# A change to a kernel

A Trainium2 kernel in raw Bass. Each change is traced through the code before it is run; then its result is given, and at the end why.

## The inputs

From the reference program:

~~~python
kernel_name = 'mk_audio_tower_d1_tok_audfeat512_r4_9cf363'
~~~

The reference program's inputs, by name, type and shape:

~~~text
x: float32 [64, 750, 2]
L0_tok_W: float32 [256, 128]
L0_tok_b: float32 [128]
L0_tok_gamma: float32 [128]
L0_tok_beta: float32 [128]
L0_attn_in_proj_w: float32 [384, 128]
L0_attn_in_proj_b: float32 [384]
L0_attn_out_proj_w: float32 [128, 128]
L0_attn_out_proj_b: float32 [128]
L0_attn_t: float32 [8]
L0_ffn_router_w: float32 [16, 128]
L0_ffn_gate_w: float32 [16, 128, 256]
L0_ffn_up_w: float32 [16, 128, 256]
L0_ffn_down_w: float32 [16, 256, 128]
~~~

## The kernel

This version passes the check below. Parts that the changes do not touch are left out, as marked.

~~~python
from contextlib import ExitStack
import numpy as np
import concourse.bass as bass
from concourse import mybir
F32 = mybir.dt.float32
U32 = mybir.dt.uint32
I32 = mybir.dt.int32
ALU = mybir.AluOpType
ACT = mybir.ActivationFunctionType
AX_X = mybir.AxisListType.X
P = 128
B = 64
S = 10
T = S // 2
D = 128
H = 8
DH = D // H
E = 16
F = 256
TOPK = 2
TOK = B * S
CHUNKS = S + 1
WROW = 2 * F + F
MAXB = TOK // P
NOV = (TOK * TOPK - E) // P
BLK = E + 1
ROWS = E * TOK
ROW = D + 3
TAIL = 4
NBUF = 4
FILL = 10
EPS_TOK = 1e-3
EPS_LN = 1e-5
FAR = -1e30
EARLY = 3
C_ID = 0
C_TRI = C_ID + P
C_ONE = C_TRI + P
C_HEAD = C_ONE + P
C_IOTA = C_HEAD + (2 * S - 1) * H
C_EBASE = C_IOTA + E
C_PAR = C_EBASE + E
C_DIST = C_PAR + P
C_THR = C_DIST + T * S
C_BLK = C_THR + MAXB - 1
C_DST = C_BLK + NOV
C_TOK = C_DST + TOPK * T
C_WQKV = C_TOK + T
C_WOUT = C_WQKV + 3 * D
C_WROUTE = C_WOUT + D
C_BQKV = C_WROUTE + E
C_END = C_BQKV + 3
# ... lines 53 to 70 left out
def audio_tower(nc, first, rows_d, gb, t_head, table, toks, expert_w, out):
    with ExitStack() as ctx:
        def sb(name, shape, dt=F32):
            return ctx.enter_context(nc.sbuf_tensor(name, shape, dt))
        def sem(name):
            return ctx.enter_context(nc.semaphore(name))
        ps = ctx.enter_context(nc.psum_tensor("ps", [P, 8, 512], F32))
# ... lines 78 to 82 left out
        zeros = sb("zeros", [P, P])
        gbo = sb("gbo", [P, 3, D])
        headT = sb("headT", [2, H])
        cst = sb("cst", [P, C_END])
# ... lines 87 to 101 left out
        bias = sb("bias", [2, T, S * H])
        prod = sb("prod", [P, T, S * P])
        sT = sb("sT", [S * H, T, P])
        mx = sb("mx", [P, 2, H])
        sc = sb("sc", [P, 2, S * H])
        ex = sb("ex", [P, 2, S * H])
        den = sb("den", [P, 2, H])
        rden = sb("rden", [P, 2, H])
        pn = sb("pn", [P, 2, S * H])
        v = sb("v", [P, S * D])
        prodv = sb("prodv", [P, T, S * D])
        oT = sb("oT", [P, T, P])
        h2 = sb("h2", [P, T, D])
        pay = sb("pay", [P, TOPK, T, ROW])
        x2T = sb("x2T", [P, T, P])
        top = sb("top", [P, T, 8])
        topi = sb("topi", [P, T, 8], U32)
        oh = sb("oh", [P, T, TOPK, E])
        mask = sb("mask", [P, T, E])
        cum = sb("cum", [P, T, E])
        chosen = sb("chosen", [1, E])
        ed = sb("ed", [P, T])
        ed1 = sb("ed1", [P, T])
        spick = sb("spick", [P, T, TOPK, E])
        slot = sb("slot", [P, T, TOPK], U32)
        ovm = sb("ovm", [1, E, MAXB - 1])
# ... lines 128 to 151 left out
        disp = nc.dram_tensor("disp", [ROWS, ROW], F32).ap()
        ybuf = nc.dram_tensor("ybuf", [TOPK * TOK, D], F32).ap()
# ... lines 154 to 159 left out
        zeros_set = sem("zeros_set")
# ... lines 161 to 167 left out
        h_ready = sem("h_ready")
        hb_ready = sem("hb_ready")
        xn_ready = sem("xn_ready")
# ... lines 171 to 177 left out
        v_ready = sem("v_ready")
# ... lines 179 to 183 left out
        scores_ps = sem("scores_ps")
        sub_ready = sem("sub_ready")
        exp_ready = sem("exp_ready")
        pn_ready = sem("pn_ready")
        pv_dve = sem("pv_dve")
        pv_pool = sem("pv_pool")
        o_ps = sem("o_ps")
        oT_ready = sem("oT_ready")
        a_ps = sem("a_ps")
# ... lines 193 to 196 left out
        x2_ready = sem("x2_ready")
        h2_ready = sem("h2_ready")
        x2T_ps = sem("x2T_ps")
        x2T_ready = sem("x2T_ready")
        lg_ps = sem("lg_ps")
        top_ready = sem("top_ready")
        ed_ready = sem("ed_ready")
        mask_ready = sem("mask_ready")
        rank_ps = sem("rank_ps")
        cnt_ps = sem("cnt_ps")
        slot_ready = sem("slot_ready")
# ... lines 208 to 231 left out
        ident = cst[:, C_ID:C_ID + P]
        outW = cst[:, C_WOUT:C_WOUT + D]
        routeW = cst[:, C_WROUTE:C_WROUTE + E]
        KEYS, QUERIES, VALUES = 0, 6, 3
        SCORES = (0, 1, 3, 4, 5)
        HEADS, ROUTE = 2, 6
        IDLE = 5
        FREED = 7
        QUAD = 32
        FIRST_HALF = 3
        KEY_ORDER = (0, 4, 1, 8, 5, 2, 9, 6, 3, 7)
        SPLIT = EARLY * P
        GATE, ROWS_T, RESULT = (0, 1, 3, 4), 5, (7, 2)
        FIRST_ROWS = (5, 7, 2)
        HALVES = ((0, 3), (3, T))
        ON_POOL = (1, 3, 4)
        def weighed(engine, i):
            before = sum(n < i for n in ON_POOL)
            if i in ON_POOL:
                engine.wait_ge(pv_pool, before + 1)
            else:
                engine.wait_ge(pv_dve, i + 1 - before)
        SENT_Y = BLK - TAIL
        def products(engine, i, a=0, b=S):
            q = ps[:, QUERIES, i * P:(i + 1) * P] if i < EARLY else qT[:, i * P - SPLIT:(i + 1) * P - SPLIT]
            return engine.tensor_tensor(
                prod[:, i, a * P:b * P].rearrange("p (k r b) -> p k r b", k=b - a, r=2),
                q.rearrange("p (r b) -> p r b", r=2).unsqueeze(1).broadcast_to([P, b - a, 2, B]),
                kT[:, a * B:b * B].rearrange("p (k b) -> p k b", k=b - a).unsqueeze(2)
                .broadcast_to([P, b - a, 2, B]), ALU.mult)
        def filled(t):
            return cst[:, C_EBASE:C_EBASE + E] if t == 0 else cum[:, t - 1, :]
        def weighted_values(engine, i):
            return engine.tensor_tensor(
                prodv[:, i, :].rearrange("p (n d) -> p n d", d=DH),
                v[:, :].rearrange("p (n d) -> p n d", d=DH),
                pn[:, i % 2, :].unsqueeze(2).broadcast_to([P, S * H, DH]), ALU.mult)
        def twice(t):
            return (xnT[:, 2 * t:2 * t + 2, :, :],
                    ps[:, t, P:2 * P].rearrange("p (r b) -> p r b", r=2).unsqueeze(2).broadcast_to([P, 2, 2, B]))
        def stream_ps(t):
            return ps[:, SCORES[t], 3 * P:3 * P + D]
        OVER_ROWS = 3
        def combined(t):
            return ps[:, (6, 1)[t // 4], (t % 4) * D:(t % 4 + 1) * D]
        block = ctx.enter_context(nc.Block())
        @block.sync
        def _(sp):
            sp.dma_start(xw[:, :], first).then_inc(in_first, 16)
            sp.dma_start(headT[:, :], t_head.partition_broadcast(2)).then_inc(in_head, 16)
            sp.wait_ge(s_blank, 2)
            sp.wait_ge(in_table, 16)
            sp.dma_start(disp.rearrange("(p n r) c -> p n (r c)", p=P, r=FILL),
                         blank[:, :, :].rearrange("p r c -> p (r c)").unsqueeze(1)
                         .broadcast_to([P, ROWS // P // FILL, FILL * ROW])).then_inc(s_filled, 16)
            for g in range(0, E, NBUF):
                sp.dma_start(expW[:, g * WROW:(g + NBUF) * WROW],
                             expert_w[:, g * WROW:(g + NBUF) * WROW]).then_inc(in_expert, 16)
            sp.dma_start(iota[:, :], toks.partition_broadcast(P)).then_inc(in_toks, 16)
            sp.wait_ge(zeros_set, 1)
            sp.dma_start(ybuf.rearrange("(p n) c -> p n c", p=P),
                         zeros[:, :].unsqueeze(1).broadcast_to([P, TOPK * T, D])).then_inc(y_clear, 16)
            sp.wait_ge(s_disp, 16 * T * TOPK)
            for u in range(NBUF):
                sp.dma_start(xs[:, u, :], disp[u * TOK:u * TOK + P, :]).then_inc(xs_in[u], 16)
            with sp.Fori(1, E // NBUF) as g:
                for u in range(NBUF):
                    row = sp.snap((g * NBUF + u) * TOK)
                    sp.wait_ge(xs_used, g * NBUF + (u - NBUF + 1))
                    sp.dma_start(xs[:, u, :], disp[bass.ds(row, P), :]).then_inc(xs_in[u], 16)
            sp.wait_ge(ctl_ready, 1)
            owner = sp.snap(sp.value_load(ctl[0:1, 1:2], min_val=0, max_val=E - 1) * WROW)
            sp.dma_start(expW[:, E * WROW:], expert_w[:, bass.ds(owner, WROW)]).then_inc(in_owner, 16)
            n_over = sp.value_load(ctl[0:1, 0:1], min_val=0, max_val=NOV)
            row = sp.value_load(ctl[0:1, 1 + NOV:2 + NOV], min_val=0, max_val=ROWS // P - 1) * P
            sp.wait_ge(xs_used, E - NBUF + 1)
            sp.dma_start(xs[:, 0, :], disp[bass.ds(row, P), :]).then_inc(xs_in[0], 16)
            for u in range(NBUF):
                sp.wait_ge(y_out[u], 16 * (SENT_Y // NBUF + (u < SENT_Y % NBUF)))
            yv = ybuf.rearrange("(p t j) c -> p t j c", p=P, j=TOPK)
            for n, (a, b) in enumerate(HALVES):
                sp.dma_start(yb[:, a:b, :, :], yv[:, a:b, :, :]).then_inc(yb_in[n], 16)
            with sp.If(n_over > 1):
                with sp.Fori(1, NOV) as i:
                    with sp.If(i < n_over):
                        row = sp.snap(sp.value_load(ctl[0:1, bass.ds(i + (1 + NOV), 1)],
                                                    min_val=0, max_val=ROWS // P - 1) * P)
                        sp.wait_ge(comb_ps, i + (TAIL - 1))
                        sp.dma_start(xs[:, 0, :], disp[bass.ds(row, P), :]).then_inc(xs_over, 16)
                        owner = sp.snap(sp.value_load(ctl[0:1, bass.ds(i + 1, 1)],
                                                      min_val=0, max_val=E - 1) * WROW)
                        sp.dma_start(expW[:, E * WROW:], expert_w[:, bass.ds(owner, WROW)]).then_inc(w_over, 16)
            sp.wait_ge(fin_ready, 1)
            sp.dma_start(out.rearrange("b (t r) d -> r b t d", r=2)[0], fin[0:B, :, :]).then_inc(s_out, 16)
            sp.wait_ge(s_out, 16 * 2)
        @block.gpsimd
        def _(pool):
            nc.gpsimd.memset(blank[:, :, :], 0.0).then_inc(s_blank, 1)
            pool.wait_ge(s_blank, 1)
            nc.gpsimd.memset(blank[:, :, D:ROW], float(4 * TOPK * TOK)).then_inc(s_blank, 1)
            pool.wait_ge(in_table, 16)
            pool.wait_ge(in_ln, 16)
            pool.wait_ge(h_ready, 2)
            nc.gpsimd.tensor_tensor(hb[:, :, :], h[:, :, :], gbo[:, 2, :].unsqueeze(1).broadcast_to([P, T, D]),
                                    ALU.add).then_inc(hb_ready, 1)
            pool.wait_ge(k_ready, 1)
            pool.wait_ge(q_ready, 1)
            for i in range(EARLY, T):
                products(nc.gpsimd, i).then_inc(prod_ready, 1)
            def weigh(i):
                pool.wait_ge(v_ready, 1)
                pool.wait_ge(pn_ready, i + 1)
                weighted_values(nc.gpsimd, i).then_inc(pv_pool, 1)
            def dispatch(t, j):
                if t == 0 and j == 0:
                    pool.wait_ge(s_filled, 16)
                pool.wait_ge(slot_ready, t + 1)
                pool.wait_ge(x2_copied if j else x2_ready, t + 1)
                nc.gpsimd.indirect_dma_start(
                    out=disp, out_offset=bass.IndirectOffsetOnAxis(ap=slot[:, t, j:j + 1], axis=0),
                    in_=pay[:, j, t, :], in_offset=None).then_inc(s_disp, 16)
            for i in ON_POOL:
                weigh(i)
            for t in range(T):
                for j in range(TOPK):
                    dispatch(t, j)
            def scatter(u, done):
                nc.gpsimd.indirect_dma_start(
                    out=ybuf, out_offset=bass.IndirectOffsetOnAxis(ap=yi[:, u:u + 1], axis=0),
                    in_=ys[:, u, :], in_offset=None, bounds_check=TOPK * TOK - 1,
                    oob_is_err=False).then_inc(done, 16)
            pool.wait_ge(y_clear, 16)
            with pool.Fori(0, SENT_Y // NBUF) as g:
                for u in range(NBUF):
                    pool.wait_ge(y_ready, g * NBUF + (u + 1))
                    pool.sem_inc(y_taken, 1)
                    scatter(u, y_out[u])
            for e in range(SENT_Y // NBUF * NBUF, SENT_Y):
                pool.wait_ge(y_ready, e + 1)
                scatter(e % NBUF, y_out[e % NBUF])
        @block.scalar
        def _(act):
            act.dma_start(rowB[:, :], rows_d).then_inc(in_rows, 16)
            act.dma_start(gbo[:, :, :].rearrange("p a d -> p (a d)"), gb.partition_broadcast(P)).then_inc(in_ln, 16)
            act.dma_start(cst[:, :], table).then_inc(in_table, 16)
            act.wait_ge(ones_set, 1)
            nc.scalar.preload_act_table_set("natural_log_exp_and_others")
            def inverse_deviation(n, kind, a, b):
                nc.scalar.activation(lnv[:, a:b], mv[:, a:b, 1], ACT.Ln,
                                     bias=eps[:, kind:kind + 1]).then_inc(ln_ready, 1)
                act.wait_ge(ln_ready, n)
                nc.scalar.activation(rstd[:, a:b], lnv[:, a:b], ACT.Exp, scale=-0.5).then_inc(rstd_ready, 1)
            act.wait_ge(eps_set, 2)
            for n in range(4):
                act.wait_ge(var_ready, n + 1)
                inverse_deviation(n + 1, n // 2, *HALVES[n % 2])
            act.wait_ge(in_table, 16)
            for t in range(0, T, 2):
                act.wait_ge(xnT_ps, t + 1)
                nc.scalar.copy(*twice(t)).then_inc(xnT_even, 1)
            act.wait_ge(qk_ps, 1)
            nc.scalar.activation(kT[:, :], ps[:, 0:2, :].rearrange("p a b -> p (a b)")[:, 0:TOK],
                                 ACT.Identity, bias=cst[:, C_BQKV + 1:C_BQKV + 2]).then_inc(k_ready, 1)
            act.wait_ge(qk_ps, 2)
            nc.scalar.copy(qT[:, :], ps[:, QUERIES + 1, 0:TOK - SPLIT]).then_inc(q_ready, 1)
            act.wait_ge(v_ps, 1)
            nc.scalar.copy(v[:, :], ps[:, VALUES:VALUES + 3, :].rearrange("p a b -> p (a b)")[:, 0:S * D]
                           ).then_inc(v_ready, 1)
            def exponent(i):
                act.wait_ge(sub_ready, i + 1)
                nc.scalar.activation(ex[:, i % 2, :], sc[:, i % 2, :], ACT.Exp).then_inc(exp_ready, 1)
            def take_scores(i):
                act.wait_ge(sT_ps, i + 1)
                nc.scalar.copy(sT[:, i, :], ps[0:S * H, SCORES[i], P:2 * P]).then_inc(sT_ready, 1)
            def take_heads(j):
                act.wait_ge(o_ps, j + 1)
                nc.scalar.activation(oT[:, j, :], ps[:, HEADS, 0:P], ACT.Identity,
                                     bias=cst[:, C_BQKV + 2:C_BQKV + 3]).then_inc(oT_ready, 1)
            def stream_deviation(t):
                act.wait_ge(stats_ready, t + 1)
                inverse_deviation(5 + t, 1, t, t + 1)
            def take_normal_T(t):
                act.wait_ge(x2T_ps, t + 1)
                nc.scalar.copy(x2T[:, t, :], ps[:, ROUTE, 0:P]).then_inc(x2T_ready, 1)
            def keep_stream(t):
                nc.scalar.copy(h2[:, t, :], stream_ps(t)).then_inc(h2_ready, 1)
                nc.scalar.copy(pay[:, 1, t, 0:D], pay[:, 0, t, 0:D]).then_inc(x2_copied, 1)
            def second_weight(t):
                act.wait_ge(top_ready, t + 1)
                nc.scalar.activation(ed[:, t:t + 1], top[:, t, 0:1], ACT.Exp, bias=top[:, t, 1:2],
                                     scale=-1.0).then_inc(ed_ready, 1)
            take_scores(0)
            take_scores(1)
            exponent(0)
            take_scores(2)
            exponent(1)
            take_scores(3)
            take_scores(4)
            exponent(2)
            take_heads(0)
            stream_deviation(0)
            exponent(3)
            take_normal_T(0)
            take_heads(1)
            keep_stream(0)
            stream_deviation(1)
            exponent(4)
            second_weight(0)
            take_normal_T(1)
            keep_stream(1)
            for j in range(2, T):
                take_heads(j)
                stream_deviation(j)
                second_weight(j - 1)
                take_normal_T(j)
                keep_stream(j)
            second_weight(T - 1)
            nc.scalar.activation(actw[:, :], ones[:, 0:1], ACT.Silu)
            def take_rows(b, src, e, bank=ROWS_T):
                act.wait_ge(xsT_ps, e + 1)
                nc.scalar.copy(xsT[:, b, :], ps[:, bank, 0:P]).then_inc(xsT_ready, 1)
                nc.scalar.copy(meta[:, bass.ds(e, 1), :].rearrange("p a c -> p (a c)"),
                               xs[:, src, D:ROW]).then_inc(xs_used, 1)
            def silu(b, e):
                act.wait_ge(g_ps, e + 1)
                nc.scalar.activation(sg[:, b, :], ps[:, GATE[b], 0:F], ACT.Silu).then_inc(sg_ready, 1)
            def take_result(b, n, e):
                act.wait_ge(y_ps, e + 1)
                nc.scalar.copy(yt[:, n, :], ps[:, RESULT[b], 0:D]).then_inc(yt_ready, 1)
            AHEAD = 3
            for e in range(AHEAD):
# ... lines 463 to 485 left out
        def _(dve):
            count = [0]
            def mark(ins):
                count[0] += 1
                ins.then_inc(dv, 1)
                return count[0]
            def need(step):
                dve.wait_ge(dv, step)
# ... lines 494 to 528 left out
            def normal(n, a, b):
                dve.wait_ge(rstd_ready, n)
                for t in range(a, b):
                    nc.vector.tensor_scalar(xn[:, t, :], h[:, t, :], mv[:, t, 0:1], rstd[:, t:t + 1],
                                            ALU.subtract, ALU.mult).then_inc(xn_ready, 1)
# ... lines 534 to 559 left out
            for i in range(EARLY):
                for a in range(0, S, S // 2):
                    products(nc.vector, i, a, a + S // 2).then_inc(prod_first, 1)
            def minus_max(i):
                b = i % 2
                dve.wait_ge(scores_ps, i + 1)
                s = ps[:, SCORES[i], 0:S * H].rearrange("p (k h) -> p k h", h=H)
                need(mark(nc.vector.tensor_reduce(mx[:, b, :], s.rearrange("p k h -> p h k"), AX_X, ALU.max)))
                nc.vector.tensor_tensor(
                    sc[:, b, :].rearrange("p (k h) -> p k h", h=H), s,
                    mx[:, b, :].unsqueeze(1).broadcast_to([P, S, H]), ALU.subtract).then_inc(sub_ready, 1)
            def stream_stats(t):
                dve.wait_ge(a_ps, t + 1)
                need(mark(nc.vector.bn_stats(stats[:, t, :], stream_ps(t))))
                nc.vector.bn_aggr(mv[:, t, :], stats[:, t, :]).then_inc(stats_ready, 1)
            def normalised(t):
                dve.wait_ge(rstd_ready, 5 + t)
                nc.vector.tensor_scalar(pay[:, 0, t, 0:D], stream_ps(t), mv[:, t, 0:1], rstd[:, t:t + 1],
                                        ALU.subtract, ALU.mult).then_inc(x2_ready, 1)
            def softmax_and_slots(i, t):
                soft, place = i < T, t >= 0
                if place:
                    dve.wait_ge(ed_ready, t + 1)
                    one = mark(nc.vector.tensor_scalar(ed1[:, t:t + 1], ed[:, t:t + 1], 1.0, None, ALU.add))
                if soft:
                    b = i % 2
                    dve.wait_ge(exp_ready, i + 1)
                    total = mark(nc.vector.tensor_reduce(den[:, b, :], ex[:, b, :].rearrange("p (k h) -> p h k", h=H),
                                                         AX_X, ALU.add))
                if place:
                    need(one)
                    best = mark(nc.vector.reciprocal(pay[:, 0, t, D + 1:D + 2], ed1[:, t:t + 1]))
                    dve.wait_ge(rank_ps, t + 1)
                    picked = mark(nc.vector.tensor_tensor(
                        spick[:, t, :, :], oh[:, t, :, :],
                        ps[:, SCORES[t], 2 * P:2 * P + E].unsqueeze(1).broadcast_to([P, TOPK, E]), ALU.mult))
                if soft:
                    need(total)
                    inverse = mark(nc.vector.reciprocal(rden[:, b, :], den[:, b, :]))
                if place:
                    need(best)
                    mark(nc.vector.tensor_tensor(pay[:, 1, t, D + 1:D + 2], ed[:, t:t + 1], pay[:, 0, t, D + 1:D + 2],
                                                 ALU.mult))
                    need(picked)
                    mark(nc.vector.tensor_tensor(cum[:, t, :], filled(t), mask[:, t, :], ALU.add))
                    with nc.allow_low_precision(reason="one whole number below 2**24 among zeros"):
                        nc.vector.tensor_reduce(slot[:, t, :], spick[:, t, :, :], AX_X,
                                                ALU.add).then_inc(slot_ready, 1)
                if soft:
                    need(inverse)
                    if i >= 2:
                        weighed(dve, i - 2)
                    nc.vector.tensor_tensor(
                        pn[:, b, :].rearrange("p (k h) -> p k h", h=H),
                        ex[:, b, :].rearrange("p (k h) -> p k h", h=H),
                        rden[:, b, :].unsqueeze(1).broadcast_to([P, S, H]), ALU.mult).then_inc(pn_ready, 1)
            def weigh(i):
                dve.wait_ge(v_ready, 1)
                dve.wait_ge(pn_ready, i + 1)
                weighted_values(nc.vector, i).then_inc(pv_dve, 1)
            def route(i):
                dve.wait_ge(lg_ps, i + 1)
                lg = ps[:, ROUTE, P:P + E]
                nc.vector.max(top[:, i, :], lg).then_inc(top_ready, 1)
                dve.wait_ge(top_ready, i + 1)
                need(mark(nc.vector.max_index(topi[:, i, :], top[:, i, :], lg)))
                need(mark(nc.vector.tensor_tensor(
                    oh[:, i, :, :], cst[:, C_IOTA:C_IOTA + E].unsqueeze(1).broadcast_to([P, TOPK, E]),
                    topi[:, i, 0:TOPK].unsqueeze(2).broadcast_to([P, TOPK, E]), ALU.is_equal)))
                nc.vector.tensor_tensor(mask[:, i, :], oh[:, i, 0, :], oh[:, i, 1, :], ALU.add).then_inc(mask_ready, 1)
            def soften(i):
                softmax_and_slots(i, -1)
            def place(t):
                softmax_and_slots(T, t)
            minus_max(0)
            minus_max(1)
            soften(0)
            weigh(0)
            minus_max(2)
            soften(1)
            soften(2)
            weigh(2)
            stream_stats(0)
            minus_max(3)
            normalised(0)
            soften(3)
            stream_stats(1)
            minus_max(4)
            route(0)
            normalised(1)
            soften(4)
            place(0)
            stream_stats(2)
            route(1)
            normalised(2)
            place(1)
            stream_stats(3)
            route(2)
            normalised(3)
            place(2)
            stream_stats(4)
            route(3)
            normalised(4)
            place(3)
            route(4)
            place(4)
            dve.wait_ge(cnt_ps, 1)
            cnt = ps[0:1, ROUTE, P + 2 * E:P + 3 * E]
            need(mark(nc.vector.tensor_tensor(chosen[:, :], cnt, cst[0:1, C_EBASE:C_EBASE + E], ALU.subtract)))
            need(mark(nc.vector.tensor_tensor(ovm[:, :, :], chosen[:, :].unsqueeze(2).broadcast_to([1, E, MAXB - 1]),
                                              cst[0:1, C_THR:C_BLK].unsqueeze(1).broadcast_to([1, E, MAXB - 1]),
# ... lines 671 to 690 left out
            def gated(b, e):
                dve.wait_ge(sg_ready, e + 1)
                nc.vector.tensor_tensor(hid[:, b, :, :].rearrange("p c s -> p (c s)"), sg[:, b, :],
                                        ps[:, GATE[b], F:2 * F], ALU.mult).then_inc(hid_ready, 1)
            def result(b, u, e):
                dve.wait_ge(y_ps, e + 1)
                nc.vector.tensor_copy(yi[:, u:u + 1], meta[:, bass.ds(e, 1), 0:1].rearrange("p a c -> p (a c)"))
                nc.vector.tensor_scalar(ys[:, u, :], ps[:, RESULT[b], 0:D],
                                        meta[:, bass.ds(e, 1), 1:2].rearrange("p a c -> p (a c)"), None,
                                        ALU.mult).then_inc(y_ready, 1)
# ... lines 701 to 706 left out
            def finish(n, e):
                if not isinstance(e, int) or e >= NBUF:
                    dve.wait_ge(y_out[n], (e - n) * (16 // NBUF))
                result(n % 2, n, e)
# ... lines 711 to 745 left out
        def _(pe):
            mm = nc.tensor.matmul
            def keep_clock(n, bank=IDLE):
                for _ in range(n):
                    mm(ps[:, bank, 0:P], zeros[:, :], zeros[:, :], start=True, stop=True)
# ... lines 751 to 769 left out
            def values(k):
                return mm(ps[:, VALUES + k // 4, (k % 4) * D:(k % 4 + 1) * D],
                          xnT[:, k, :, :].rearrange("p r b -> p (r b)"),
                          cst[:, C_WQKV + 2 * D:C_WQKV + 3 * D], start=True, stop=True)
# ... lines 774 to 785 left out
            def scores(i, first=0, end=S):
                if first == 0:
                    if i == 0:
                        pe.wait_ge(bias_ready, 1)
                        pe.wait_ge(k_ready, 1)
                    if i == 2:
                        pe.wait_ge(v_ready, 1)
                    for g in range(0, S * H, QUAD):
                        m = min(QUAD, S * H - g)
                        mm(ps[g:g + m, SCORES[i], P:2 * P], bias[:, i, g:g + m], cst[0:2, C_PAR:C_PAR + P],
                           start=True, stop=False)
                    if i >= EARLY:
                        pe.wait_ge(prod_ready, i + 1 - EARLY)
                for n in range(first, end):
                    k = KEY_ORDER[n]
                    if i < EARLY and n in (0, FIRST_HALF):
                        pe.wait_ge(prod_first, 2 * i + (1 if n == 0 else 2))
                    g = k * H // QUAD * QUAD
                    m = min(QUAD, S * H - g)
                    w = C_HEAD + (S - 1) * H - (k * H - g)
                    last = mm(ps[g:g + m, SCORES[i], P:2 * P], cst[:, w:w + m], prod[:, i, k * P:(k + 1) * P],
                              start=False, stop=k in (3, 7, 9))
                if end == S:
                    last.then_inc(sT_ps, 1)
            def scores_T(i):
                pe.wait_ge(sT_ready, i + 1)
                nc.tensor.transpose(ps[:, SCORES[i], 0:S * H], sT[:, i, :],
                                    cst[0:S * H, C_ID:C_ID + S * H]).then_inc(scores_ps, 1)
            def heads_T(i):
                weighed(pe, i)
                if i >= 1:
                    pe.wait_ge(oT_ready, i)
                for k in range(S):
                    last = mm(ps[:, HEADS, 0:P], prodv[:, i, k * D:(k + 1) * D], ident,
                              start=(k == 0), stop=(k == S - 1))
                last.then_inc(o_ps, 1)
            def stream(i):
                if i == 0:
                    pe.wait_ge(hb_ready, 1)
                pe.wait_ge(sub_ready, i + 1)
                mm(stream_ps(i), ident, hb[:, i, :], start=True, stop=False)
            def project(i):
                pe.wait_ge(oT_ready, i + 1)
                mm(stream_ps(i), oT[:, i, :], outW, start=False, stop=True).then_inc(a_ps, 1)
            def normal_T(i):
                pe.wait_ge(x2_ready, i + 1)
                nc.tensor.transpose(ps[:, ROUTE, 0:P], pay[:, 0, i, 0:D], ident).then_inc(x2T_ps, 1)
            def logits(i):
                pe.wait_ge(x2T_ready, i + 1)
                mm(ps[:, ROUTE, P:P + E], x2T[:, i, :], routeW, start=True, stop=True).then_inc(lg_ps, 1)
            def first_rows(i):
                if i >= 1:
                    pe.wait_ge(slot_ready, i)
                pe.wait_ge(x2_ready, i + 1)
                pe.wait_ge(h2_ready, i + 1)
                mm(ps[:, SCORES[i], 2 * P:2 * P + E], cst[:, C_ONE:C_ONE + P], filled(i), start=True, stop=False)
            def ranks(i):
                o = ps[:, SCORES[i], 2 * P:2 * P + E]
                pe.wait_ge(mask_ready, i + 1)
                mm(o, cst[:, C_TRI:C_TRI + P], mask[:, i, :], start=False, stop=True).then_inc(rank_ps, 1)
            scores(0)
            scores(1)
            scores_T(0)
            scores(2)
            scores_T(1)
            scores(3)
            scores_T(2)
            scores(4)
            scores_T(3)
            scores_T(4)
            stream(0)
            heads_T(0)
            project(0)
            stream(1)
            heads_T(1)
            normal_T(0)
            project(1)
            logits(0)
            for j in range(2, T):
                stream(j)
                heads_T(j)
                first_rows(j - 2)
                ranks(j - 2)
                normal_T(j - 1)
                project(j)
                logits(j - 1)
            keep_clock(3, FREED)
            first_rows(T - 2)
            ranks(T - 2)
            keep_clock(4, FREED)
            normal_T(T - 1)
            keep_clock(2, FREED)
            logits(T - 1)
            keep_clock(4, FREED)
            first_rows(T - 1)
            ranks(T - 1)
            keep_clock(4, FREED)
            pe.wait_ge(slot_ready, T)
            mm(ps[:, ROUTE, P + 2 * E:P + 3 * E], cst[:, C_ONE:C_ONE + P], filled(T),
               start=True, stop=True).then_inc(cnt_ps, 1)
            keep_clock(16)
            pe.wait_ge(in_expert, 16 * (E // NBUF))
            def rows_T(src, e, landed, count, bank=ROWS_T):
                pe.wait_ge(landed, count)
                nc.tensor.transpose(ps[:, bank, 0:P], xs[:, src, 0:D], ident).then_inc(xsT_ps, 1)
            def gate_up(b, e, w):
                pe.wait_ge(xsT_ready, e + 1)
                for c in range(4):
                    last = mm(ps[:, GATE[b], c * P:(c + 1) * P],
                              expW[:, w * WROW + c * P:w * WROW + (c + 1) * P], xsT[:, b, :], start=True, stop=True)
                last.then_inc(g_ps, 1)
            def down(b, r, e, w):
# ... lines 898 to 901 left out
                last.then_inc(y_ps, 1)
            def combine(n, made, first=False):
                pe.wait_ge(yt_ready, made)
                pe.wait_ge(comb_ready, made)
# ... lines 906 to 943 left out
_ARGS = ["first", "rows", "gb", "t_head", "table", "toks", "expert_w"]
def kernel(x, L0_tok_W, L0_tok_b, L0_tok_gamma, L0_tok_beta, L0_attn_in_proj_w, L0_attn_in_proj_b,
# ... lines 946 to 953 left out
    ex = [a(_np.asarray(L0_ffn_gate_w).transpose(1, 0, 2)),
          a(_np.asarray(L0_ffn_up_w).transpose(1, 0, 2)),
          a(_np.asarray(L0_ffn_down_w).reshape(E, 2, P, D).transpose(2, 0, 1, 3).reshape(P, E, 2 * D))]
# ... lines 957 to 971 left out
    for name in _ARGS:
        v = a(data[name])
        arrays[name + "_dram"] = v
        args.append(nc.dram_tensor(name + "_dram", v.shape, _mybir.dt.from_np(v.dtype), kind="ExternalInput").ap())
    out = nc.dram_tensor("out_dram", (B, S, D), _mybir.dt.float32, kind="ExternalOutput").ap()
# ... lines 977 to 980 left out
~~~

## The check

Each version is built for the chip and then run in the instruction-level simulator with its race detector on. The run must end, and the outputs must be finite and agree with the reference within bounds. A version can fail by a data race, a semaphore race, a deadlock, NaN or inf, wrong values, a read of memory that it has not written, or a refusal by the build. The simulator fills memory that was never written with NaN and refuses most reads of bytes that still belong to an earlier tile.

## Change 1, to the kernel above

~~~diff
--- before.py
+++ after.py
@@ -32,7 +32,7 @@
 EPS_TOK = 1e-3
 EPS_LN = 1e-5
 FAR = -1e30
-EARLY = 3
+EARLY = 2
 C_ID = 0
 C_TRI = C_ID + P
 C_ONE = C_TRI + P
@@ -104,10 +104,8 @@
         sT = sb("sT", [S * H, T, P])
         mx = sb("mx", [P, 2, H])
         sc = sb("sc", [P, 2, S * H])
-        ex = sb("ex", [P, 2, S * H])
         den = sb("den", [P, 2, H])
         rden = sb("rden", [P, 2, H])
-        pn = sb("pn", [P, 2, S * H])
         v = sb("v", [P, S * D])
         prodv = sb("prodv", [P, T, S * D])
         oT = sb("oT", [P, T, P])
@@ -118,10 +116,10 @@
         topi = sb("topi", [P, T, 8], U32)
         oh = sb("oh", [P, T, TOPK, E])
         mask = sb("mask", [P, T, E])
-        cum = sb("cum", [P, T, E])
+        rest = sb("rest", [P, P])
         chosen = sb("chosen", [1, E])
         ed = sb("ed", [P, T])
-        ed1 = sb("ed1", [P, T])
+        lnw = sb("lnw", [P, T])
         spick = sb("spick", [P, T, TOPK, E])
         slot = sb("slot", [P, T, TOPK], U32)
         ovm = sb("ovm", [1, E, MAXB - 1])
@@ -184,9 +182,7 @@
         scores_ps = sem("scores_ps")
         sub_ready = sem("sub_ready")
         exp_ready = sem("exp_ready")
-        pn_ready = sem("pn_ready")
         pv_dve = sem("pv_dve")
-        pv_pool = sem("pv_pool")
         o_ps = sem("o_ps")
         oT_ready = sem("oT_ready")
         a_ps = sem("a_ps")
@@ -201,6 +197,9 @@
         lg_ps = sem("lg_ps")
         top_ready = sem("top_ready")
         ed_ready = sem("ed_ready")
+        lnw_ready = sem("lnw_ready")
+        weight_ready = sem("weight_ready")
+        rest_ready = sem("rest_ready")
         mask_ready = sem("mask_ready")
         rank_ps = sem("rank_ps")
         cnt_ps = sem("cnt_ps")
@@ -234,23 +233,16 @@
         routeW = cst[:, C_WROUTE:C_WROUTE + E]
         KEYS, QUERIES, VALUES = 0, 6, 3
         SCORES = (0, 1, 3, 4, 5)
-        HEADS, ROUTE = 2, 6
+        HEADS, ROUTE = 2, (6, 7)
         IDLE = 5
-        FREED = 7
+        FREED = 2
         QUAD = 32
         FIRST_HALF = 3
         KEY_ORDER = (0, 4, 1, 8, 5, 2, 9, 6, 3, 7)
         SPLIT = EARLY * P
-        GATE, ROWS_T, RESULT = (0, 1, 3, 4), 5, (7, 2)
+        GATE, ROWS_T, RESULT = (1, 3, 4, 0), 5, (7, 2)
         FIRST_ROWS = (5, 7, 2)
         HALVES = ((0, 3), (3, T))
-        ON_POOL = (1, 3, 4)
-        def weighed(engine, i):
-            before = sum(n < i for n in ON_POOL)
-            if i in ON_POOL:
-                engine.wait_ge(pv_pool, before + 1)
-            else:
-                engine.wait_ge(pv_dve, i + 1 - before)
         SENT_Y = BLK - TAIL
         def products(engine, i, a=0, b=S):
             q = ps[:, QUERIES, i * P:(i + 1) * P] if i < EARLY else qT[:, i * P - SPLIT:(i + 1) * P - SPLIT]
@@ -259,21 +251,18 @@
                 q.rearrange("p (r b) -> p r b", r=2).unsqueeze(1).broadcast_to([P, b - a, 2, B]),
                 kT[:, a * B:b * B].rearrange("p (k b) -> p k b", k=b - a).unsqueeze(2)
                 .broadcast_to([P, b - a, 2, B]), ALU.mult)
-        def filled(t):
-            return cst[:, C_EBASE:C_EBASE + E] if t == 0 else cum[:, t - 1, :]
-        def weighted_values(engine, i):
-            return engine.tensor_tensor(
-                prodv[:, i, :].rearrange("p (n d) -> p n d", d=DH),
-                v[:, :].rearrange("p (n d) -> p n d", d=DH),
-                pn[:, i % 2, :].unsqueeze(2).broadcast_to([P, S * H, DH]), ALU.mult)
+        def count_ps():
+            return ps[:, SCORES[0], 2 * P:2 * P + E]
+        def weights_ps(i):
+            return ps[:, SCORES[i], 0:S * H]
         def twice(t):
             return (xnT[:, 2 * t:2 * t + 2, :, :],
                     ps[:, t, P:2 * P].rearrange("p (r b) -> p r b", r=2).unsqueeze(2).broadcast_to([P, 2, 2, B]))
         def stream_ps(t):
             return ps[:, SCORES[t], 3 * P:3 * P + D]
-        OVER_ROWS = 3
+        OVER_ROWS = 4
         def combined(t):
-            return ps[:, (6, 1)[t // 4], (t % 4) * D:(t % 4 + 1) * D]
+            return ps[:, (6, 3)[t // 4], (t % 4) * D:(t % 4 + 1) * D]
         block = ctx.enter_context(nc.Block())
         @block.sync
         def _(sp):
@@ -331,27 +320,22 @@
             nc.gpsimd.memset(blank[:, :, D:ROW], float(4 * TOPK * TOK)).then_inc(s_blank, 1)
             pool.wait_ge(in_table, 16)
             pool.wait_ge(in_ln, 16)
-            pool.wait_ge(h_ready, 2)
+            pool.wait_ge(xn_ready, T)
             nc.gpsimd.tensor_tensor(hb[:, :, :], h[:, :, :], gbo[:, 2, :].unsqueeze(1).broadcast_to([P, T, D]),
                                     ALU.add).then_inc(hb_ready, 1)
             pool.wait_ge(k_ready, 1)
             pool.wait_ge(q_ready, 1)
             for i in range(EARLY, T):
                 products(nc.gpsimd, i).then_inc(prod_ready, 1)
-            def weigh(i):
-                pool.wait_ge(v_ready, 1)
-                pool.wait_ge(pn_ready, i + 1)
-                weighted_values(nc.gpsimd, i).then_inc(pv_pool, 1)
             def dispatch(t, j):
                 if t == 0 and j == 0:
                     pool.wait_ge(s_filled, 16)
                 pool.wait_ge(slot_ready, t + 1)
+                pool.wait_ge(weight_ready, TOPK * t + j + 1)
                 pool.wait_ge(x2_copied if j else x2_ready, t + 1)
                 nc.gpsimd.indirect_dma_start(
                     out=disp, out_offset=bass.IndirectOffsetOnAxis(ap=slot[:, t, j:j + 1], axis=0),
                     in_=pay[:, j, t, :], in_offset=None).then_inc(s_disp, 16)
-            for i in ON_POOL:
-                weigh(i)
             for t in range(T):
                 for j in range(TOPK):
                     dispatch(t, j)
@@ -389,6 +373,8 @@
             for t in range(0, T, 2):
                 act.wait_ge(xnT_ps, t + 1)
                 nc.scalar.copy(*twice(t)).then_inc(xnT_even, 1)
+            nc.scalar.activation(rest[:, :], cst[:, C_TRI:C_TRI + P], ACT.Identity, bias=cst[:, C_ONE:C_ONE + 1],
+                                 scale=-1.0).then_inc(rest_ready, 1)
             act.wait_ge(qk_ps, 1)
             nc.scalar.activation(kT[:, :], ps[:, 0:2, :].rearrange("p a b -> p (a b)")[:, 0:TOK],
                                  ACT.Identity, bias=cst[:, C_BQKV + 1:C_BQKV + 2]).then_inc(k_ready, 1)
@@ -399,7 +385,7 @@
                            ).then_inc(v_ready, 1)
             def exponent(i):
                 act.wait_ge(sub_ready, i + 1)
-                nc.scalar.activation(ex[:, i % 2, :], sc[:, i % 2, :], ACT.Exp).then_inc(exp_ready, 1)
+                nc.scalar.activation(weights_ps(i), sc[:, i % 2, :], ACT.Exp).then_inc(exp_ready, 1)
             def take_scores(i):
                 act.wait_ge(sT_ps, i + 1)
                 nc.scalar.copy(sT[:, i, :], ps[0:S * H, SCORES[i], P:2 * P]).then_inc(sT_ready, 1)
@@ -412,40 +398,59 @@
                 inverse_deviation(5 + t, 1, t, t + 1)
             def take_normal_T(t):
                 act.wait_ge(x2T_ps, t + 1)
-                nc.scalar.copy(x2T[:, t, :], ps[:, ROUTE, 0:P]).then_inc(x2T_ready, 1)
+                nc.scalar.copy(x2T[:, t, :], ps[:, ROUTE[t % 2], 0:P]).then_inc(x2T_ready, 1)
             def keep_stream(t):
                 nc.scalar.copy(h2[:, t, :], stream_ps(t)).then_inc(h2_ready, 1)
                 nc.scalar.copy(pay[:, 1, t, 0:D], pay[:, 0, t, 0:D]).then_inc(x2_copied, 1)
-            def second_weight(t):
+            def weight_sum(t):
                 act.wait_ge(top_ready, t + 1)
                 nc.scalar.activation(ed[:, t:t + 1], top[:, t, 0:1], ACT.Exp, bias=top[:, t, 1:2],
                                      scale=-1.0).then_inc(ed_ready, 1)
+                act.wait_ge(ed_ready, t + 1)
+                nc.scalar.activation(lnw[:, t:t + 1], ed[:, t:t + 1], ACT.Ln,
+                                     bias=cst[:, C_ONE:C_ONE + 1]).then_inc(lnw_ready, 1)
+            def weights(t):
+                act.wait_ge(lnw_ready, t + 1)
+                nc.scalar.activation(pay[:, 0, t, D + 1:D + 2], lnw[:, t:t + 1], ACT.Exp,
+                                     scale=-1.0).then_inc(weight_ready, 1)
+                act.wait_ge(weight_ready, TOPK * t + 1)
+                nc.scalar.activation(pay[:, 1, t, D + 1:D + 2], ed[:, t:t + 1], ACT.Copy,
+                                     scale=pay[:, 0, t, D + 1:D + 2]).then_inc(weight_ready, 1)
             take_scores(0)
+            exponent(0)
             take_scores(1)
-            exponent(0)
             take_scores(2)
             exponent(1)
-            take_scores(3)
-            take_scores(4)
             exponent(2)
             take_heads(0)
+            take_scores(3)
             stream_deviation(0)
+            take_heads(1)
             exponent(3)
             take_normal_T(0)
-            take_heads(1)
+            take_scores(4)
+            stream_deviation(1)
             keep_stream(0)
-            stream_deviation(1)
+            take_heads(2)
+            take_normal_T(1)
             exponent(4)
-            second_weight(0)
-            take_normal_T(1)
+            weight_sum(0)
+            stream_deviation(2)
+            weights(0)
             keep_stream(1)
-            for j in range(2, T):
+            for j in range(3, T):
                 take_heads(j)
+                take_normal_T(j - 1)
+                weight_sum(j - 2)
                 stream_deviation(j)
-                second_weight(j - 1)
-                take_normal_T(j)
-                keep_stream(j)
-            second_weight(T - 1)
+                weights(j - 2)
+                keep_stream(j - 1)
+            weight_sum(T - 2)
+            take_normal_T(T - 1)
+            weights(T - 2)
+            keep_stream(T - 1)
+            weight_sum(T - 1)
+            weights(T - 1)
             nc.scalar.activation(actw[:, :], ones[:, 0:1], ACT.Silu)
             def take_rows(b, src, e, bank=ROWS_T):
                 act.wait_ge(xsT_ps, e + 1)
@@ -576,50 +581,27 @@
                 dve.wait_ge(rstd_ready, 5 + t)
                 nc.vector.tensor_scalar(pay[:, 0, t, 0:D], stream_ps(t), mv[:, t, 0:1], rstd[:, t:t + 1],
                                         ALU.subtract, ALU.mult).then_inc(x2_ready, 1)
-            def softmax_and_slots(i, t):
-                soft, place = i < T, t >= 0
-                if place:
-                    dve.wait_ge(ed_ready, t + 1)
-                    one = mark(nc.vector.tensor_scalar(ed1[:, t:t + 1], ed[:, t:t + 1], 1.0, None, ALU.add))
-                if soft:
-                    b = i % 2
-                    dve.wait_ge(exp_ready, i + 1)
-                    total = mark(nc.vector.tensor_reduce(den[:, b, :], ex[:, b, :].rearrange("p (k h) -> p h k", h=H),
-                                                         AX_X, ALU.add))
-                if place:
-                    need(one)
-                    best = mark(nc.vector.reciprocal(pay[:, 0, t, D + 1:D + 2], ed1[:, t:t + 1]))
-                    dve.wait_ge(rank_ps, t + 1)
-                    picked = mark(nc.vector.tensor_tensor(
-                        spick[:, t, :, :], oh[:, t, :, :],
-                        ps[:, SCORES[t], 2 * P:2 * P + E].unsqueeze(1).broadcast_to([P, TOPK, E]), ALU.mult))
-                if soft:
-                    need(total)
-                    inverse = mark(nc.vector.reciprocal(rden[:, b, :], den[:, b, :]))
-                if place:
-                    need(best)
-                    mark(nc.vector.tensor_tensor(pay[:, 1, t, D + 1:D + 2], ed[:, t:t + 1], pay[:, 0, t, D + 1:D + 2],
-                                                 ALU.mult))
-                    need(picked)
-                    mark(nc.vector.tensor_tensor(cum[:, t, :], filled(t), mask[:, t, :], ALU.add))
-                    with nc.allow_low_precision(reason="one whole number below 2**24 among zeros"):
-                        nc.vector.tensor_reduce(slot[:, t, :], spick[:, t, :, :], AX_X,
-                                                ALU.add).then_inc(slot_ready, 1)
-                if soft:
-                    need(inverse)
-                    if i >= 2:
-                        weighed(dve, i - 2)
-                    nc.vector.tensor_tensor(
-                        pn[:, b, :].rearrange("p (k h) -> p k h", h=H),
-                        ex[:, b, :].rearrange("p (k h) -> p k h", h=H),
-                        rden[:, b, :].unsqueeze(1).broadcast_to([P, S, H]), ALU.mult).then_inc(pn_ready, 1)
+            softened = {}
+            def soften(i):
+                b = i % 2
+                dve.wait_ge(exp_ready, i + 1)
+                need(mark(nc.vector.tensor_reduce(den[:, b, :], weights_ps(i).rearrange("p (k h) -> p h k", h=H),
+                                                  AX_X, ALU.add)))
+                need(mark(nc.vector.reciprocal(rden[:, b, :], den[:, b, :])))
+                softened[i] = mark(nc.vector.tensor_tensor(
+                    weights_ps(i).rearrange("p (k h) -> p k h", h=H),
+                    weights_ps(i).rearrange("p (k h) -> p k h", h=H),
+                    rden[:, b, :].unsqueeze(1).broadcast_to([P, S, H]), ALU.mult))
             def weigh(i):
                 dve.wait_ge(v_ready, 1)
-                dve.wait_ge(pn_ready, i + 1)
-                weighted_values(nc.vector, i).then_inc(pv_dve, 1)
+                need(softened[i])
+                nc.vector.tensor_tensor(
+                    prodv[:, i, :].rearrange("p (n d) -> p n d", d=DH),
+                    v[:, :].rearrange("p (n d) -> p n d", d=DH),
+                    weights_ps(i).unsqueeze(2).broadcast_to([P, S * H, DH]), ALU.mult).then_inc(pv_dve, 1)
             def route(i):
                 dve.wait_ge(lg_ps, i + 1)
-                lg = ps[:, ROUTE, P:P + E]
+                lg = ps[:, ROUTE[i % 2], P:P + E]
                 nc.vector.max(top[:, i, :], lg).then_inc(top_ready, 1)
                 dve.wait_ge(top_ready, i + 1)
                 need(mark(nc.vector.max_index(topi[:, i, :], top[:, i, :], lg)))
@@ -627,35 +609,40 @@
                     oh[:, i, :, :], cst[:, C_IOTA:C_IOTA + E].unsqueeze(1).broadcast_to([P, TOPK, E]),
                     topi[:, i, 0:TOPK].unsqueeze(2).broadcast_to([P, TOPK, E]), ALU.is_equal)))
                 nc.vector.tensor_tensor(mask[:, i, :], oh[:, i, 0, :], oh[:, i, 1, :], ALU.add).then_inc(mask_ready, 1)
-            def soften(i):
-                softmax_and_slots(i, -1)
             def place(t):
-                softmax_and_slots(T, t)
+                dve.wait_ge(rank_ps, t + 1)
+                need(mark(nc.vector.tensor_tensor(spick[:, t, :, :], oh[:, t, :, :],
+                                                  count_ps().unsqueeze(1).broadcast_to([P, TOPK, E]), ALU.mult)))
+                with nc.allow_low_precision(reason="one whole number below 2**24 among zeros"):
+                    nc.vector.tensor_reduce(slot[:, t, :], spick[:, t, :, :], AX_X, ALU.add).then_inc(slot_ready, 1)
             minus_max(0)
-            minus_max(1)
             soften(0)
             weigh(0)
+            minus_max(1)
             minus_max(2)
             soften(1)
+            weigh(1)
+            stream_stats(0)
             soften(2)
+            normalised(0)
             weigh(2)
-            stream_stats(0)
             minus_max(3)
-            normalised(0)
+            stream_stats(1)
             soften(3)
-            stream_stats(1)
+            normalised(1)
+            weigh(3)
+            route(0)
             minus_max(4)
-            route(0)
-            normalised(1)
+            stream_stats(2)
             soften(4)
+            normalised(2)
+            weigh(4)
             place(0)
-            stream_stats(2)
             route(1)
-            normalised(2)
+            stream_stats(3)
             place(1)
-            stream_stats(3)
+            normalised(3)
             route(2)
-            normalised(3)
             place(2)
             stream_stats(4)
             route(3)
@@ -664,7 +651,7 @@
             route(4)
             place(4)
             dve.wait_ge(cnt_ps, 1)
-            cnt = ps[0:1, ROUTE, P + 2 * E:P + 3 * E]
+            cnt = ps[0:1, SCORES[0], 2 * P:2 * P + E]
             need(mark(nc.vector.tensor_tensor(chosen[:, :], cnt, cst[0:1, C_EBASE:C_EBASE + E], ALU.subtract)))
             need(mark(nc.vector.tensor_tensor(ovm[:, :, :], chosen[:, :].unsqueeze(2).broadcast_to([1, E, MAXB - 1]),
                                               cst[0:1, C_THR:C_BLK].unsqueeze(1).broadcast_to([1, E, MAXB - 1]),
@@ -812,7 +799,7 @@
                 nc.tensor.transpose(ps[:, SCORES[i], 0:S * H], sT[:, i, :],
                                     cst[0:S * H, C_ID:C_ID + S * H]).then_inc(scores_ps, 1)
             def heads_T(i):
-                weighed(pe, i)
+                pe.wait_ge(pv_dve, i + 1)
                 if i >= 1:
                     pe.wait_ge(oT_ready, i)
                 for k in range(S):
@@ -822,67 +809,79 @@
             def stream(i):
                 if i == 0:
                     pe.wait_ge(hb_ready, 1)
-                pe.wait_ge(sub_ready, i + 1)
+                pe.wait_ge(pv_dve, i + 1)
                 mm(stream_ps(i), ident, hb[:, i, :], start=True, stop=False)
             def project(i):
                 pe.wait_ge(oT_ready, i + 1)
                 mm(stream_ps(i), oT[:, i, :], outW, start=False, stop=True).then_inc(a_ps, 1)
             def normal_T(i):
                 pe.wait_ge(x2_ready, i + 1)
-                nc.tensor.transpose(ps[:, ROUTE, 0:P], pay[:, 0, i, 0:D], ident).then_inc(x2T_ps, 1)
+                nc.tensor.transpose(ps[:, ROUTE[i % 2], 0:P], pay[:, 0, i, 0:D], ident).then_inc(x2T_ps, 1)
             def logits(i):
                 pe.wait_ge(x2T_ready, i + 1)
-                mm(ps[:, ROUTE, P:P + E], x2T[:, i, :], routeW, start=True, stop=True).then_inc(lg_ps, 1)
-            def first_rows(i):
-                if i >= 1:
-                    pe.wait_ge(slot_ready, i)
-                pe.wait_ge(x2_ready, i + 1)
-                pe.wait_ge(h2_ready, i + 1)
-                mm(ps[:, SCORES[i], 2 * P:2 * P + E], cst[:, C_ONE:C_ONE + P], filled(i), start=True, stop=False)
+                mm(ps[:, ROUTE[i % 2], P:P + E], x2T[:, i, :], routeW, start=True, stop=True).then_inc(lg_ps, 1)
+            def first_rows():
+                pe.wait_ge(x2_ready, 1)
+                pe.wait_ge(h2_ready, 1)
+                mm(count_ps(), cst[:, C_ONE:C_ONE + P], cst[:, C_EBASE:C_EBASE + E], start=True, stop=False,
+                   skip_group_check=True)
             def ranks(i):
-                o = ps[:, SCORES[i], 2 * P:2 * P + E]
                 pe.wait_ge(mask_ready, i + 1)
-                mm(o, cst[:, C_TRI:C_TRI + P], mask[:, i, :], start=False, stop=True).then_inc(rank_ps, 1)
+                mm(count_ps(), cst[:, C_TRI:C_TRI + P], mask[:, i, :], start=False, stop=True,
+                   skip_group_check=True).then_inc(rank_ps, 1)
+            def later_rows(i):
+                if i == 0:
+                    pe.wait_ge(rest_ready, 1)
+                pe.wait_ge(slot_ready, i + 1)
+                return mm(count_ps(), rest[:, :], mask[:, i, :], start=False, stop=True, skip_group_check=True)
             scores(0)
-            scores(1)
+            scores(1, 0, 3)
             scores_T(0)
-            scores(2)
+            scores(1, 3, S)
+            scores(2, 0, 3)
             scores_T(1)
-            scores(3)
+            scores(2, 3, S)
+            scores(3, 0, 3)
             scores_T(2)
-            scores(4)
-            scores_T(3)
-            scores_T(4)
             stream(0)
             heads_T(0)
+            scores(3, 3, 6)
             project(0)
+            scores(3, 6, S)
             stream(1)
+            scores_T(3)
             heads_T(1)
+            scores(4, 0, 4)
+            project(1)
             normal_T(0)
-            project(1)
+            scores(4, 4, S)
             logits(0)
+            scores_T(4)
             for j in range(2, T):
                 stream(j)
                 heads_T(j)
-                first_rows(j - 2)
-                ranks(j - 2)
+                if j == 3:
+                    first_rows()
+                if j == 4:
+                    later_rows(0)
+                if j >= 3:
+                    ranks(j - 3)
+                project(j)
                 normal_T(j - 1)
-                project(j)
                 logits(j - 1)
-            keep_clock(3, FREED)
-            first_rows(T - 2)
-            ranks(T - 2)
+            later_rows(1)
+            ranks(2)
             keep_clock(4, FREED)
             normal_T(T - 1)
             keep_clock(2, FREED)
             logits(T - 1)
+            later_rows(2)
+            ranks(3)
             keep_clock(4, FREED)
-            first_rows(T - 1)
-            ranks(T - 1)
+            later_rows(3)
+            ranks(4)
             keep_clock(4, FREED)
-            pe.wait_ge(slot_ready, T)
-            mm(ps[:, ROUTE, P + 2 * E:P + 3 * E], cst[:, C_ONE:C_ONE + P], filled(T),
-               start=True, stop=True).then_inc(cnt_ps, 1)
+            later_rows(4).then_inc(cnt_ps, 1)
             keep_clock(16)
             pe.wait_ge(in_expert, 16 * (E // NBUF))
             def rows_T(src, e, landed, count, bank=ROWS_T):
~~~

### Trace

1. The diff, hunk by hunk.
 - `EARLY` 3→2: `SPLIT` 256, `qT` takes 384 columns of bank 7, DVE products for i=0,1, Pool products for i=2,3,4.
 - Buffers: `ex`, `pn`, `cum`, `ed1` go; `rest` [P,P] and `lnw` come.
 - Semaphores: `pn_ready`, `pv_pool` go; `lnw_ready`, `weight_ready`, `rest_ready` come.
 - Banks: `ROUTE` (6,7), `FREED` 2, `GATE` (1,3,4,0), `OVER_ROWS` 4, fifth `combined` in bank 3.
 - Helpers: `filled`, `weighed`, `weighted_values` go; `count_ps` (bank 0, columns 256:272) and `weights_ps(i)` (bank SCORES[i], 0:80) come.
 - Pool: `hb` waits `xn_ready` T; its weighing goes; `dispatch` waits `weight_ready`.
 - ACT: writes `rest`, exponentials into PSUM, router weights through Ln/Exp/Copy; new order.
 - DVE: softmax in PSUM, all weighing, shorter `place`, new order; `cnt` read from bank 0.
 - PE: one running count in bank 0, split `scores`, new order, `first_rows` waits only for tile 0.

2. Space. Per partition `rest` adds 512 B, `qT` presumably 512 B, `lnw` replaces `ed1`. `ex` and `pn` free 1280 B and `cum` 320 B. Usage falls.

3. Are the operands legal? `exponent` writes fp32 to PSUM from ACT. `soften` takes `weights_ps(i)` in PSUM and `rden` in SBUF; `weigh` takes `v` in SBUF and the weights in PSUM. Each DVE operation has at most one PSUM tensor input, as the Trainium skill's PSUM page demands. Pool no longer weighs, so it meets no PSUM operand. The new ACT operations take [P,1] scale or bias pointers from SBUF.

4. Softmax hand-offs, i=0. `scores_T(0)` raises `scores_ps`; `minus_max(0)` reads and raises `sub_ready`=1; `exponent(0)` then overwrites bank 0 columns 0:80. `soften(0)` waits `exp_ready`≥1, and each DVE dependency has `need(mark(...))`. `weigh(0)` has `need(softened[0])`. `stream(0)` waits `pv_dve`≥1 before its start=True write to bank 0. For i=2, `sc[:,0]` is rewritten by `minus_max(2)` after `soften(0)` consumed `exp_ready` 1. For i=4, `soften(2)` stands before `minus_max(4)`. Closed by those waits.

5. Split scores. Keys 0,4,1 belong to the first half, so `scores(1,0,3)` waits `prod_first` 3 and the rest waits 4. `scores(2,0,3)` waits `v_ready` and `prod_ready` 1; i=3 waits 2, i=4 waits 3. The operations inserted between parts use other banks: scores(3) is in bank 4 while `scores_T(2)` is in 3, `stream(0)` in 0 and `heads_T(0)` in 2. No start clears another open group.

6. Can the order deadlock? PE reaches `scores_T(0)` after `take_scores(0)`; ACT `exponent(0)` follows `minus_max(0)`. `scores(1,3,S)` feeds `take_scores(1)`, then `take_scores(2)`, then `exponent(1)` from `minus_max(1)`. `minus_max(2)` gets `scores_ps` 3, `take_heads(0)` gets `o_ps` 1, and `project(0)` gets `oT_ready` 1. Middle: `stream_stats(0)` has `a_ps` 1, `normalised(0)` has `rstd_ready` 5, `take_normal_T(0)` has `x2T_ps` 1, and `exponent(3)` has `sub_ready` 4. At j=3 `ranks(0)` feeds `place(0)`; at j=4 `later_rows(0)` needs `slot_ready` 1. Last: `ranks(3)` needs mask 4 from `route(3)`, and `place(4)` needs rank 5. No cycle appears.

7. Running count. `first_rows` starts with `C_EBASE`; `ranks(0)` adds TRI·mask0; `later_rows(0)` adds (1−TRI)·mask0, leaving ones·mask0. `rest` is written as −TRI+1 and guarded by `rest_ready`. No start=True enters bank 0 afterwards until the count is consumed in the printed lines. After `later_rows(4)`, row 0 holds the total that `chosen` expects. `later_rows(i)` waits `slot_ready` i+1, so DVE has left bank 0. Values are right.

8. Router weights. `ed`=exp(top1−top0), `lnw`=ln(1+ed), w0=exp(−lnw), w1=ed·w0. `weight_ready` climbs 2t+1, 2t+2, matching `TOPK*t+j+1`. At t=4 it ends at 10. Sound.

9. Route banks. Reuse distance is two: `route(0)` precedes `normalised(2)`, which releases `normal_T(2)`; `route(1)` precedes `normalised(3)`; `route(2)` precedes `normalised(4)`. Bank 7's earlier reader, the `qT` copy, is ordered through `q_ready`, Pool products and `prod_ready`. `FREED` bank 2 is used after `project(4)` waited `oT_ready` 5, so `take_heads(4)` is done.

10. Waits lost with the old `first_rows(i)`: `x2_ready` i+1 and `h2_ready` i+1 for every i. Now PE waits `h2_ready`≥1 only. Which bank readers did the others hold back? `keep_stream(t)` reads `stream_ps(t)`, bank SCORES[t], columns 384:512. Banks 1, 3 and 4 are next used by expert matmuls, after rows arrive; those need `s_disp`, hence `x2_copied` 5, hence every `keep_stream`. Bank 5 differs: `keep_clock(16)` defaults to `IDLE = 5`, which is SCORES[4], and it runs before any row wait.

11. Is `keep_clock(16)` ordered after `keep_stream(4)` some other way? PE's last facts from ACT are `oT_ready` 5 and `x2T_ready` 5. ACT then runs `weights(3)` and only afterwards `h2[:, 4, :]` from bank 5. Through DVE: `slot_ready` 5 comes from `place(4)`, which waits only `rank_ps` 5; `ranks(4)` waits `mask_ready` 5; `route(4)` waits `lg_ps` 5, itself after `x2T_ready` 5. DVE's latest wait on ACT is `rstd_ready` 9, earlier still. `weight_ready` and `x2_copied` go to Pool, which PE does not wait for here. Nothing orders the pair. Before the change, `first_rows(T - 1)` waited `h2_ready` 5.

12. Does it matter? The bytes differ: PE writes 0:128, ACT reads 384:512. But both touch bank 5 on the same quadrants, and the Trainium skill's PSUM page says disjoint columns of one bank still collide, so guarding goes by bank and quadrant. The surviving `h2_ready` 1 before columns 256:272 of bank 0 guards exactly such a pair. In time, ACT's copy has two small operations ahead of it while PE goes through route, rank, place and a matmul, so an actual overlap is unlikely; the order rests on speed alone.

13. Left-out places: the Q projection's use of `SPLIT`, the tail's `GATE` indices and the `combine` code are not decided here. The bank renaming is consistent index by index: the fifth `combined` stays with GATE[1] and `OVER_ROWS` with GATE[2].

14. Weighing. Values, counts and progress hold. The one fault is the unordered bank 5 pair: PE `keep_clock(16)` against ACT `keep_stream(4)`. A detector that judges by bank and by ordering should report it; one that looks only at bytes or at actual overlap would let it through. The forecast is a data race, with real doubt.

Verdict before the run: it fails with a data race (chance of passing: 42 in 100).

### Result

The version failed with a data race.

~~~text
PsumBankConflict: PSUM bank conflict (core 0): PE WRITE(ps) and the earlier Activation READ(ps) both use PSUM bank 5, partitions 0-31, and nothing orders them: the earlier instruction is Activation instruction #73 and engine PE is only synchronized with Activation instructions through #70.
Prior Instruction I-487 : ACT TensorCopy out=[dt.float32@h2_set+512:[[640, 128], [1, 128]]] in=[dt.float32@ps_set+2944:[[4096, 128], [1, 128]]]  update:S[h2_ready]++1
Current Instruction I-1435 :  PE Matmult out=[dt.float32@ps_set+2560:[[4096, 128], [1, 128]]] in=[dt.float32@zeros_set:[[128, 128], [1, 128]], dt.float32@zeros_set:[[128, 128], [1, 128]]] start_tensor_calc=True stop_tensor_calc=True tile_size=(128, 128) tile_position=(0, 0) 
~~~

## Trying a fix

Step 11 found this. Activation #73 is the `h2[:, 4, :]` copy, `ps` offset 2944 (bank 5, column 384); PE is synchronized through #70, likely `take_normal_T(4)`. The PE write at 2560 is `keep_clock(16)`. The repair must restore the lost wait for `h2_ready` 5 there.

~~~diff
--- before.py
+++ after.py
@@ -883,4 +883,5 @@
             keep_clock(4, FREED)
             later_rows(4).then_inc(cnt_ps, 1)
+            pe.wait_ge(h2_ready, T)
             keep_clock(16)
             pe.wait_ge(in_expert, 16 * (E // NBUF))
~~~

`keep_stream` raises `h2_ready` once per tile, so the fifth increment is the completion of the bank 5 read. ACT reaches it with `x2T_ps` 5 and `top_ready` 4, both raised before PE waits, so no cycle forms. `cnt_ps` is still raised first. `normalised(4)`, the other bank 5 reader, is held by `x2_ready` 5. The remaining risk is a hidden fault in the expert part, where `GATE` and `combined` moved banks among left-out lines. Chance of passing: 88 in 100.

The patched version passed the check.

The run confirms that the wait closes the pair and that the order completes; nothing was run on a chip. The patch cures the fault, giving up only that the burst may overlap `keep_stream(4)`. "Must restore" is too strong: by the code, `keep_clock(16, FREED)` would also separate them. Nor is `normalised(4)` "the other bank 5 reader": `stream_stats(4)`, for one, reads `stream_ps(4)` too. `GATE` and `combined` change in printed lines, but part of their use is left out; there the try's forecast rested on lines not shown, and the run found no fault in them.

## Why change 1 failed

The rule that decides the case is the one on the Trainium skill's PSUM page: two engines on one bank and quadrant collide even at disjoint columns, so the order has to be kept by bank and quadrant. Before the change, `first_rows(T - 1)` waited `h2_ready` 5 ahead of the same burst; after it, PE waits `h2_ready` 1 only. A run on a chip could be harmed if the two overlap in time, with an error status and wrong read data; whether they would overlap is not run.

The trace in hindsight. The forecast was right, and steps 10 and 11 hold: they found the lost waits, picked out the pair and showed that no other path orders it. The doubt of steps 12 and 14 is settled for the checker: it judges by bank and by ordering, not by shared bytes or observed overlap. Step 13 left the Q projection, the tail indices and the `combine` code open because their lines are left out; the patched version keeps them and passes. Step 2's growth of `qT` was presumed from an allocation not printed. Step 3 says too much of the new ACT operations: the first one in `weights` is written with the immediate scale -1.0 and no bias pointer.

To carry over. When a per-tile wait is reduced to one for the first tile only, list every later access by that engine to each tile's PSUM bank, clock-keeping matmuls with a default bank included, and find what still orders it after the other engine's last access to the same bank and quadrant, at any column.
